# A change to a kernel

A Trainium2 kernel in Tile. Each change is traced through the code before it is run; then its result is given, and at the end why.

## The inputs

From the reference program:

~~~python
kernel_name = 'mk_gnn_preln_d1_gnn_r8_4a04e2'
_drawn_inputs = setup_inputs
def setup_inputs(seed: int=0):
    np.random.seed(seed)
    _w = jnp.asarray
    def _rec_inputs():
        import jax
        import jax.numpy as jnp
        _gk = jax.random.key(seed)
        x = -0.0003713 + 1 * jax.random.normal(jax.random.fold_in(_gk, 1), (12500, 128), jnp.float32)
        src = jax.random.randint(jax.random.fold_in(_gk, 2), (200000,), 0, 12500, jnp.int32)
        dst = jnp.minimum((12500 * jax.random.uniform(jax.random.fold_in(_gk, 3), (200000,)) ** 2.0).astype(jnp.int32), 99999)
        _o = jnp.argsort(dst, stable=True)
        src = src[_o]
        dst = dst[_o]
        edge_type_4 = jax.random.randint(jax.random.fold_in(_gk, 12), (200000,), 0, 4, jnp.int32)
        return (x, src, dst, edge_type_4)
    x, src, dst, edge_type_4 = _rec_inputs()
    def _L0_gnn_setup():
        import jax, jax.numpy as jnp
        import numpy as np
        N_NODES = 12500
        N_EDGES = 75000
        IN_FEATS = 128
        OUT_FEATS = 128
        N_ETYPES = 4
        key = jax.random.key(seed)
        k_x, k_ei, k_et, k_w, k_b = jax.random.split(key, 5)
        x = jax.random.normal(k_x, (N_NODES, IN_FEATS), dtype=jnp.float32)
        edge_index = jax.random.randint(k_ei, (2, N_EDGES), 0, N_NODES, dtype=jnp.int64)
        edge_types = jax.random.randint(k_et, (N_EDGES,), 0, N_ETYPES, dtype=jnp.int64)
        W = jax.random.normal(k_w, (N_ETYPES, IN_FEATS, OUT_FEATS), dtype=jnp.float32) * (1.0 / np.sqrt(IN_FEATS))
        b = jax.random.normal(k_b, (N_ETYPES, OUT_FEATS), dtype=jnp.float32) * 0.01
        return {'x': x, 'edge_index': edge_index, 'edge_types': edge_types, 'W': W, 'b': b}
    _L0_gnn_all = _L0_gnn_setup()
    _L0_gnn_in = {k: v for k, v in _L0_gnn_all.items() if k in ('W', 'b')}
    del _L0_gnn_all
    return {'x': x, 'src': src, 'dst': dst, 'edge_type_4': edge_type_4, 'L0_gnn_W': _L0_gnn_in['W'], 'L0_gnn_b': _L0_gnn_in['b']}
def setup_inputs(seed=0):
    import zlib
    import numpy as np
    out = dict(_drawn_inputs(seed))
    spreads = {}
    factors = {'L0_gnn_b': 2.754}
    for name, (base, spread) in spreads.items():
        noise = np.random.default_rng([zlib.crc32(name.encode()), seed]).standard_normal(out[name].shape)
        drawn = base * np.exp(spread * noise) if base else spread * noise
        out[name] = jnp.asarray(drawn.astype(out[name].dtype))
    for name, factor in factors.items():
        out[name] = (out[name] * factor).astype(out[name].dtype)
    return out
~~~

## The kernel

This version passes the check below. Parts that the changes do not touch are left out, as marked.

~~~python
from contextlib import ExitStack
import concourse.bass as bass
import concourse.tile as tile
from concourse import mybir
from concourse._compat import with_exitstack
from concourse.masks import make_identity
F32 = mybir.dt.float32
BF16 = mybir.dt.bfloat16
F16 = mybir.dt.float16
F8 = mybir.dt.float8e4
I32 = mybir.dt.int32
U16 = mybir.dt.uint16
AF = mybir.ActivationFunctionType
ALU = mybir.AluOpType
AX = mybir.AxisListType
PSUM = bass.MemoryType.PSUM
DRAM = bass.MemoryType.DRAM
DVE = mybir.EngineType.DVE
P = 128
EPS = 1e-5
XG = 8
G = 16
SG = 4
WIN = 32
LEAD = 2
ROOM = 6
C0 = 496
VBMAX = 112
MANY = 16
HB = 4
# ... lines 31 to 37 stand in the diff
    ctx: ExitStack,
    tc: tile.TileContext,
    x: bass.AP,
    src: bass.AP,
    dst: bass.AP,
    etype: bass.AP,
    w: bass.AP,
    b: bass.AP,
    out: bass.AP,
):
    nc = tc.nc
    N, D = x.shape
    E = src.shape[0]
    NT, _, DO = w.shape
    assert D == P and DO == P
    NW = -(-N // P)
    T = -(-E // P)
    TB = -(-T // P)
    NFULL = E // P
    REST = E - NFULL * P
    D3 = 3 * D
    N3 = 3 * NT
    assert NT * WIN == P
    DENSE = -(-C0 // P)
    E0 = C0 * P
    TM = T - C0
    BM = -(-TM // P)
    assert C0 % 16 == 0 and C0 <= NFULL
    q = E0 / E
    ND = int(N * q**2 + 5 * 2 * q * N * (q * (1 - q) / E) ** 0.5) // 8 * 8 + 8
    caps = []
    for d in range(ND):
        many = E * (((d + 1) / N) ** 0.5 - (d / N) ** 0.5)
        caps.append(max(1, -(-int(many + 6 * many**0.5) // P)))
    levels = [sum(c > k for c in caps) for k in range(max(caps))]
    starts_of = [sum(levels[:k]) for k in range(len(levels) + 1)]
    NS = starts_of[-1]
    ends_in = [12, 8, 4, 3]
    FULL = (TM - sum(ends_in)) // G
    def window_of(c):
        m = min((c - C0) // G, FULL)
        end = (C0 + (m + 1) * G if m < FULL else T) * P / E
        a_node = E * ((end**2 + 1 / N) ** 0.5 - end)
        return next((n for n in range(8, WIN, 2) if (n - 1) * a_node > P + 5 * P**0.5), WIN)
    NDT = -(-ND // P)
    PAIRS = next(
# ... lines 84 to 91 left out
    VB = VBMAX
# ... lines 93 to 103 left out
    def slots_of(u):
        if u[0] is not None and u[0][0] == 0 and u[0][1] >= PAIRS:
            return [(u[0][1], None)]
        got = []
        for v, by in zip(u, (1.0, 256.0)):
# ... lines 109 to 120 left out
    def rows_of(j):
        return min(P, N - j * P)
    def load_nodes(t, j0, j1):
        n = j1 - j0
        if j1 <= NL:
            nc.sync.dma_start(t[:, :n, :], bass.AP(x.tensor, x.offset + j0 * D, [[NW * D, P], [D, n], [1, D]]))
        else:
            rows = x[: (P - 1) * NW, :].rearrange("(p j) d -> p j d", j=NW)
            nc.sync.dma_start(t[: P - 16, :n, :], rows[: P - 16, j0:j1, :])
            nc.sync.dma_start(t[P - 16 : P - 1, :n, :], rows[P - 16 :, j0:j1, :])
            nc.sync.dma_start(t[P - 1 :, :n, :], x[:n, :].rearrange("(p j) d -> p j d", p=1))
    def edge_rows(t, a, c0, c1, rest):
        full = min(c1, NFULL)
        nb = (full - c0) // P
        left = full - c0 - nb * P
        if left or full < c1:
            nc.vector.memset(t[:, nb, :], rest)
            if left:
                rows = a[(c0 + nb * P) * P : full * P].rearrange("(p e) -> p e", e=P)
                even = left // 16 * 16
                for p0, p1 in ((0, even), (even, left)):
                    if p1 > p0:
                        nc.sync.dma_start(t[p0:p1, nb, :], rows[p0:p1])
            if full < c1 and REST:
                nc.sync.dma_start(t[left : left + 1, nb, :REST], a[NFULL * P :].rearrange("(p e) -> p e", p=1))
        if nb:
            nc.sync.dma_start(
                t[:, :nb, :], a[c0 * P : (c0 + nb * P) * P].rearrange("(b p e) -> p b e", p=P, e=P)
            )
    const = ctx.enter_context(tc.tile_pool(name="const", bufs=1))
    dram = ctx.enter_context(tc.tile_pool(name="dram", bufs=1, space=DRAM))
    htab = dram.tile([P * NW, D3], BF16, name="htab")
    sums = dram.tile([NW * P + 2 * P, DO], F32, name="sums")
    srcT = const.tile([P, TURN, P], I32, name="srcT")
    keyT = const.tile([P, TURN, P], F32, name="keyT")
    brow = const.tile([1, TM], I32, name="brow")
    head = const.tile([P, BM], F32, name="head")
    ring = const.tile([P, RING + WIN], F32, name="ring")
    acc = const.tile([P, NDT * P], F32, name="acc")
    wsb = const.tile([P, NT, DO], F32, name="wsb")
    b12 = const.tile([N3, DO], BF16, name="b12")
# ... lines 162 to 168 stand in the diff
    s_ps = mid.enter_context(tc.tile_pool(name="s_ps", bufs=2, space=PSUM))
    y_ps = mid.enter_context(tc.tile_pool(name="y_ps", bufs=1, space=PSUM))
    a_ps = mid.enter_context(tc.tile_pool(name="a_ps", bufs=1, space=PSUM))
    early = ExitStack()
    whats = ExitStack()
    wpool = whats.enter_context(tc.tile_pool(name="what", bufs=1))
    prep = early.enter_context(tc.tile_pool(name="prep", bufs=1))
    npool = early.enter_context(tc.tile_pool(name="nodes", bufs=2))
    aheads = early.enter_context(tc.tile_pool(name="aheads", bufs=4))
    ident = const.tile([P, P], F32, name="ident")
    make_identity(nc, ident)
    ends = const.tile([P, BM, 2], F32, name="ends")
    row_i = const.tile([P, BM], I32, name="row_i")
    nc.gpsimd.iota(row_i, pattern=[[P, BM]], base=0, channel_multiplier=1)
    rowf = const.tile([P, BM], F32, name="rowf")
    nc.vector.tensor_copy(rowf, row_i)
    span = const.tile([P, BM], F32, name="span")
    more = const.tile([P, BM], F32, name="more")
    nc.vector.memset(span, float(window_of(C0)))
    for m in range(G, TM, G):
        wider = window_of(C0 + m) - window_of(C0 + m - G)
        if wider:
            nc.vector.tensor_scalar(more, rowf, m - 0.5, float(wider), ALU.is_gt, ALU.mult)
            nc.vector.tensor_add(span, span, more)
    QB = max(2, DENSE)
    def prep_edges(m0, m1, prep, QB):
        n = m1 - m0
        c0, c1 = C0 + m0 * P, min(C0 + m1 * P, T)
        si = prep.tile([P, QB, P], I32, name="si")
        edge_rows(si, src, c0, c1, 0)
        ty = prep.tile([P, QB, P], I32, name="ty")
        edge_rows(ty, etype, c0, c1, NT)
        di = prep.tile([P, QB, P], I32, name="di")
        edge_rows(di, dst, c0, c1, N - 1)
        if c1 > NFULL and REST:
            r = (NFULL - c0) % P
            nc.sync.dma_start(
                di[r : r + 1, n - 1, REST:], dst[E - (P - REST) :].rearrange("(p e) -> p e", p=1)
            )
        sf = prep.tile([P, QB, P], F32, name="sf")
        nc.vector.tensor_copy(sf[:, :n], si[:, :n])
        pg = x_ps.tile([P, QB, P], F32, name="pt")
        for q in range(n):
            nc.tensor.transpose(pg[:, q, :], sf[:, q, :], ident)
        nc.scalar.copy(srcT[:, m0 % TURN : m0 % TURN + n, :], pg[:, :n, :])
        nc.vector.tensor_copy(head[:, m0:m1], di[:, :n, 0])
        rel = prep.tile([P, QB, P], F32, name="si")
        for q in range(n):
            nc.vector.tensor_scalar(rel[:, q, :], di[:, q, :], head[:, m0 + q : m0 + q + 1], None, ALU.subtract)
        key = prep.tile([P, QB, P], F32, name="sf")
        for q in range(n):
            nc.vector.scalar_tensor_tensor(
                key[:, q, :], ty[:, q, :], span[:, m0 + q : m0 + q + 1], rel[:, q, :], op0=ALU.mult, op1=ALU.add
            )
        pk = x_ps.tile([P, QB, P], F32, name="pt")
        for q in range(n):
            nc.tensor.transpose(pk[:, q, :], key[:, q, :], ident)
        nc.scalar.copy(keyT[:, m0 % TURN : m0 % TURN + n, :], pk[:, :n, :])
# ... lines 227 to 232 stand in the diff
    prep_edges(0, 1, prep, QB)
    first1 = const.tile([P, DENSE], F32, name="first1")
    what = wpool.tile([P, 3, DENSE, P], F16, name="what")
    def prep_dense():
        si = prep.tile([P, QB, P], I32, name="si")
        edge_rows(si, src, 0, C0, 0)
        ty = prep.tile([P, QB, P], I32, name="ty")
        edge_rows(ty, etype, 0, C0, 0)
        di = prep.tile([P, QB, P], I32, name="di")
        edge_rows(di, dst, 0, C0, -1)
        n = slice(0, DENSE)
        nc.vector.tensor_single_scalar(first1, di[:, n, 0], 1.0, op=ALU.add)
        if C0 % P:
            nc.vector.tensor_scalar(
                first1[:, DENSE - 1 :], first1[:, DENSE - 1 :], past[:, 0:1], None, ALU.add
            )
        nc.vector.tensor_scalar(what[:, 0], di[:, n], 1.0, 2047.0, ALU.add, ALU.min)
        lo = prep.tile([P, QB, P], I32, name="sf")
        nc.vector.tensor_single_scalar(lo[:, n], si[:, n], float(-(-(1 << 16) // NW)), op=ALU.mult)
        nc.vector.tensor_single_scalar(lo[:, n], lo[:, n], 16, op=ALU.arith_shift_right)
        bk = prep.tile([P, QB, P], F32, name="rel")
        nc.vector.scalar_tensor_tensor(bk[:, n], lo[:, n], float(-NW), si[:, n], op0=ALU.mult, op1=ALU.add)
        over = prep.tile([P, QB, P], F32, name="key")
        nc.vector.tensor_single_scalar(over[:, n], bk[:, n], -0.5, op=ALU.is_lt)
        nc.vector.tensor_sub(what[:, 1], lo[:, n], over[:, n])
        nc.vector.scalar_tensor_tensor(bk[:, n], over[:, n], float(NW), bk[:, n], op0=ALU.mult, op1=ALU.add)
        nc.vector.tensor_scalar(over[:, n], ty[:, n], 1.0, float(P), ALU.add, ALU.mult)
        nc.vector.scalar_tensor_tensor(
            what[:, 2], bk[:, n], float(NT * P), over[:, n], op0=ALU.mult, op1=ALU.add
        )
    iota_i = prep.tile([P, P], I32, name="iota_i")
    nc.gpsimd.iota(iota_i, pattern=[[1, P]], base=0, channel_multiplier=0)
    iota_b = const.tile([P, P], BF16, name="iota_b")
    nc.vector.tensor_copy(iota_b, iota_i)
    iota_d = prep.tile([P, NB], I32, name="iota_d", bufs=1)
    nc.gpsimd.iota(iota_d, pattern=[[1, NB]], base=1, channel_multiplier=0)
    cidx_i = const.tile([P, DENSE], I32, name="cidx_i")
# ... lines 270 to 299 left out
    def stats(xt, n, r, what, tag):
# ... lines 301 to 309 left out
        nc.vector.scalar_tensor_tensor(
            var[:r, :n], var[:r, :n], 0.25 * D, var[:r, :n], op0=ALU.mult, op1=ALU.mult
        )
        nc.vector.tensor_tensor(var[:r, :n], var[:r, :n], sums2[:r, :n, 1], ALU.add)
        nc.scalar.activation(rstd[:r, :n], var[:r, :n], AF.Sqrt, bias=eps[:r], scale=1.0 / D)
        nc.vector.reciprocal(rstd[:r, :n], rstd[:r, :n])
        nc.vector.scalar_tensor_tensor(
            nmr[:r, :n], sums2[:r, :n, 0], -0.5, rstd[:r, :n], op0=ALU.mult, op1=ALU.mult
        )
        return rstd, nmr
    def normalize(xt, h, n, r, of):
        rstd, nmr = of
        for k in range(n):
            nc.scalar.activation(h(k), xt(k), AF.Relu, bias=nmr[:r, k : k + 1], scale=rstd[:r, k : k + 1])
    seen_x = {}
    def look(j0, j1, r):
        xt = npool.tile([P, XG, D], F32, name="xt", bufs=10)
        load_nodes(xt, j0, j1)
        seen_x[j0] = xt, stats(lambda k: xt[:r, k, :], j1 - j0, r, aheads, "t")
    tabling = []
    def table(j0, j1, r):
        n = j1 - j0
        xt, of = seen_x.pop(j0)
        h = npool.tile([P, XG, D], F32, name="h")
        h3 = npool.tile([P, XG, 3, D], BF16, name="h3")
        normalize(lambda k: xt[:r, k, :], lambda k: h[:r, k, :], n, r, of)
        nc.scalar.copy(h3[:r, :n, 0, :], h[:r, :n, :])
        yield True
        nc.vector.tensor_sub(h[:r, :n, :], h[:r, :n, :], h3[:r, :n, 0, :])
        nc.scalar.copy(h3[:r, :n, 1, :], h[:r, :n, :])
        yield True
        nc.vector.tensor_sub(h3[:r, :n, 2, :], h[:r, :n, :], h3[:r, :n, 1, :])
        nc.sync.dma_start(
            htab.rearrange("(p j) f -> p j f", j=NW)[:, j0:j1, :], h3[:, :n].rearrange("p j c d -> p j (c d)")
        )
    def table_steps():
        for t in list(tabling):
            if next(t, None) is None:
                tabling.remove(t)
    tables = []
    for j0, j1 in ((0, NL), (NL, NW)):
        for j in range(j0, j1, XG):
# ... lines 352 to 383 stand in the diff
        for t in range(NT):
            nc.tensor.matmul(
                pc[t * CG : (t + 1) * CG, :g, :], three, ohv[:, :g, t, :], start=True, stop=True, tile_position=(0, t * CG)
            )
        cnt = spool.tile([P, G * WIN], BF16, name="cnt")[:, : G * win].rearrange("p (g n) -> p g n", g=G)
        nc.scalar.copy(cnt[:, :g], pc[:, :g])
        for i0 in range(0, g, SG):
            i1 = min(i0 + SG, g)
# ... lines 392 to 422 stand in the diff
        xt = outp.tile([P, OT, D], F32, name="xo")
        if nf:
            nc.sync.dma_start(xt[:, :nf, :], x[j0 * P : (j0 + nf) * P, :].rearrange("(j p) d -> p j d", p=P))
        if j0 + nf < j1:
            r = rows_of(j1 - 1)
            nc.sync.dma_start(xt[:r, nf, :], x[(j1 - 1) * P :, :])
        return xt
    def leave(j0, j1, of, c0):
        nf = min(j1, N // P) - j0
        xt = seen_out.pop(j0) if j0 in seen_out else fetch(j0, j1)
        pt = x_ps.tile([P, OT, DO], F32, name="pt")
        for j in range(j0, j1):
# ... lines 435 to 460 stand in the diff
        jb = min(ja + OT, NW, (ja * P // RING + 1) * RING // P)
        flushes.append((ja, jb, 0))
    assert NDT * P <= RING - 512
    def due(jb):
        q = (min(jb * P, N) / N) ** 0.5
        return T * q + 2 + ROOM * (q * (1 - q) * E) ** 0.5 / P - C0
    flushes = [(ja, jb, due(jb)) for ja, jb, _ in flushes]
    r = TM - sum(ends_in) - FULL * G
    sizes = [G] * FULL + ([r] if r else []) + ends_in
    starts = [sum(sizes[:i]) for i in range(len(sizes))]
    final = len(sizes) - 1
    goes = [
        next((i for i in [*range(1, FULL), final - 1] if starts[i] + sizes[i] >= c), final)
        for ja, _, c in flushes
    ]
    bad = const.tile([P, 5], F32, name="bad")
    def check_chunks():
# ... lines 478 to 480 left out
        for (ja, jb, _), i in zip(flushes, goes):
            if starts[i] + sizes[i] < TM:
                nc.vector.tensor_scalar(
                    step, rowf, starts[i] + sizes[i] - 0.5, (jb - ja) * float(P), ALU.is_gt, ALU.mult
# ... lines 485 to 487 left out
        nc.vector.tensor_sub(low, head, low)
        nc.vector.tensor_reduce(hi[:, 0:1], ends[:, :, 0], AX.X, ALU.max)
        nc.vector.tensor_reduce(hi[:, 1:2], ends[:, :, 1], AX.X, ALU.min)
        nc.vector.tensor_reduce(hi[:, 2:3], low, AX.X, ALU.min)
        nc.vector.tensor_reduce(hi[:, 3:4], low, AX.X, ALU.max)
        nc.vector.tensor_single_scalar(bad[:, 0:1], hi[:, 0:1], -0.5, op=ALU.is_gt)
        nc.vector.tensor_single_scalar(bad[:, 1:3], hi[:, 1:3], -0.5, op=ALU.is_lt)
        nc.vector.tensor_single_scalar(bad[:, 3:4], hi[:, 3:4], RING - WIN + 0.5, op=ALU.is_gt)
    def check_all():
        nc.vector.tensor_single_scalar(bad[:, 4:5], most, MANY + 0.5, op=ALU.is_gt)
        many = const.tile([P, 3], F32, name="many")
        nc.vector.tensor_reduce(many[:, 0:1], bad, AX.X, ALU.add)
        nc.vector.tensor_copy(many[:, 1:2], seen)
        nc.vector.tensor_copy(many[:, 2:3], held)
        pb = x_ps.tile([P, 3], F32, name="pt")
# ... lines 503 to 518 left out
    def make_slots(dix):
        pieces = lambda n: [(a, min(a + 512, n)) for a in range(0, n, 512)]
        d1 = dix.tile([P, NS], F16, name="d1")
# ... lines 522 to 528 left out
        def one_hots(of, by, op, a, z):
            got = []
# ... lines 531 to 535 left out
        def first_chunk(a, z):
            below = one_hots(d1, first1, ALU.is_gt, a, z)
            yield True
            pq = x_ps.tile([P, 512], F32, name="pt")
# ... lines 540 to 543 left out
            yield True
            nc.vector.tensor_scalar(qa[:, a:z], pq[:, : z - a], -1.0, 0.0, ALU.add, ALU.max)
        yield from pipelined(first_chunk(a, z) for a, z in pieces(ND))
        d = 0
        while d < ND:
            e = d
            while e < ND and caps[e] == caps[d]:
                e += 1
            nc.vector.tensor_scalar(nth[:, d:e], d1[:, d:e], 0.0, float(caps[d]), ALU.mult, ALU.add)
            d = e
        nc.vector.tensor_add(nth, nth, qa[:, :ND])
        for k, n in enumerate(levels[1:], 1):
            s = slice(starts_of[k], starts_of[k] + n)
            nc.vector.tensor_single_scalar(qa[:, s], qa[:, :n], float(k), op=ALU.add)
            nc.vector.tensor_copy(d1[:, s], d1[:, :n])
        yield True
        def pick_out(q, a, z, before):
            n = z - a
            sels = one_hots(q, cidx, ALU.is_equal, a, z)
            yield True
            pd = x_ps.tile([P, 512], F32, name="pt")
            pv = x_ps.tile([P, 512], F32, name="pt")
            for j in range(DENSE):
                nc.tensor.matmul(pd[:, :n], what[:, 0, j, :], sels[j][:, :n], start=(j == 0), stop=(j == DENSE - 1))
            for j in range(DENSE):
                for v in (1, 2):
                    nc.tensor.matmul(
                        pv[:, :n],
                        what[:, v, j, :],
                        sels[j][:, :n],
                        start=(j == 0 and v == 1),
                        stop=(j == DENSE - 1 and v == 2),
# ... lines 576 to 582 stand in the diff
            else:
                nc.vector.tensor_mul(packed[:, a:z], pv[:, :n], mask[:, :n])
        jobs = []
        for a, z in pieces(NS):
            jobs.append(pick_out(qa, a, z, False))
            if a < ND:
                jobs.append(pick_out(nth, a, min(z, ND), True))
        yield from pipelined(jobs)
        def unpack(a, z):
# ... lines 592 to 598 stand in the diff
            nc.vector.tensor_single_scalar(hk[:, :n], hk[:, :n], NT - 1, op=ALU.bitwise_and)
            ohs = []
# ... lines 601 to 607 stand in the diff
            yield True
            pn = x_ps.tile([N3, 512], F32, name="pt")
            for t in range(NT):
                nc.tensor.matmul(pn[:, :n], pick_a[:, t, :], ohs[t][:, :n], start=(t == 0), stop=(t == NT - 1))
            nc.scalar.copy(cnt12[:, a:z], pn[:, :n])
        for a, z in pieces(NS):
            yield from unpack(a, z)
            yield True
        one, two = slice(PAIRS, ND, 2), slice(PAIRS + 1, ND, 2)
        nc.vector.tensor_scalar(byT, hkT[:, two], 0.5, 255.0, ALU.is_gt, ALU.mult)
        nc.vector.tensor_single_scalar(byT, byT, 1.0, op=ALU.add)
        for of in (loT, hkT):
            nc.vector.tensor_tensor(of[:, one], of[:, one], of[:, two], ALU.add)
        nc.vector.memset(seen, 0.0)
        nc.vector.tensor_reduce(seen[:N3], cnt12, AX.X, ALU.add)
        for a, z in pieces(ND):
            pn = x_ps.tile([P, 512], F32, name="pt")
            todo = [k for k, n in enumerate(levels) if n > a]
            for k in todo:
                n = min(levels[k], z) - a
                nc.tensor.matmul(
# ... lines 629 to 631 left out
                    start=(k == todo[0]),
                    stop=(k == todo[-1]),
                )
            yield True
            nc.vector.tensor_tensor(acc[:, a:z], acc[:, a:z], pn[:, : z - a], ALU.add)
    def count(vs, counts):
        todo = []
        for i, u in enumerate(units(vs)):
            of = slots_of(u)
            todo += [(i, c, by, n == 0, n == len(of) - 1) for n, (c, by) in enumerate(of)]
        both = sdp.tile([P, VB // 2], F32, name="both", bufs=2)
        for s0 in range(0, len(todo), OB):
            part = todo[s0 : s0 + OB]
            o1 = ohp.tile([P, OB, P], BF16, name="o1")
            o2 = ohp.tile([P, OB, NB], BF16, name="o2")
            for k, (i, s, by, first, last) in enumerate(part):
# ... lines 648 to 654 left out
            for k, (i, s, by, first, last) in enumerate(part):
                if first:
                    pb = x_ps.tile([P, NB], F32, name="pt")
# ... lines 658 to 665 left out
                yield (s0 + k + 1) / len(todo)
        n = len(vs) // 2
        bi = sdp.tile([P, VB // 2], I32, name="bi")
        nc.vector.tensor_copy(bi[:, :n], both[:, :n])
        bb = sdp.tile([P, 2, VB // 2], I32, name="bb")
        nc.vector.tensor_single_scalar(bb[:, 0, :n], bi[:, :n], 255, op=ALU.bitwise_and)
        nc.vector.tensor_single_scalar(bb[:, 1, :n], bi[:, :n], 8, op=ALU.arith_shift_right)
        bf = sdp.tile([P, 2, VB // 2], F32, name="bf")
        nc.vector.tensor_copy(bf[:, :, :n], bb[:, :, :n])
        top = sdp.tile([P, 2], F32, name="top")
        nc.vector.tensor_reduce(top[:, 0:1], bf[:, :, :n], AX.XY, ALU.max)
        nc.vector.tensor_reduce(top[:, 1:2], bf[:, :, :n], AX.XY, ALU.add)
        nc.vector.tensor_max(most, most, top[:, 0:1])
        nc.vector.tensor_add(held, held, top[:, 1:2])
    def multiply(vs, counts):
        nv = len(vs)
        counts = counts.bitcast(F8)
        pa = a_ps.tile([P, VB * NT], F32, name="pa")
        for j0 in range(0, NW, HB):
            j1 = min(j0 + HB, NW)
            hs = hsp.tile([P, HB, D3], BF16, name="hs")
            nc.sync.dma_start(hs[:, : j1 - j0, :], htab.rearrange("(p j) f -> p j f", j=NW)[:, j0:j1, :])
            for j in range(j0, j1):
                for c in range(3):
                    nc.tensor.matmul(
                        pa[:, : nv * NT],
                        hs[:, j - j0, c * D : (c + 1) * D],
                        counts[:, j, : nv * NT],
                        start=(j == 0 and c == 0),
                        stop=(j == NW - 1 and c == 2),
                    )
            if j1 < NW:
                yield j1 / NW
        sd = sdp.tile([P, VB // 2, NT, 2], F32, name="sd")
        nc.scalar.activation(
            sd[:, : nv // 2].rearrange("p v t m -> p (v t m)"), pa[:, : nv * NT], AF.Copy, scale=512.0
        )
        py = y_ps.tile([P, VB], F32, name="py")
        for t in range(NT):
            nc.tensor.matmul(py[:, :nv].rearrange("p (v m) -> p v m", m=2), wsb[:, t, :], sd[:, : nv // 2, t, :], start=(t == 0), stop=(t == NT - 1))
        i = 0
        while i < nv:
            if vs[i] is None:
                i += 1
                continue
            k, d = vs[i]
            n = next((m for m in range(1, nv - i) if vs[i + m] != (k, d + m)), nv - i)
            nc.vector.tensor_tensor(acc[:, d : d + n], acc[:, d : d + n], py[:, i : i + n], ALU.add)
            i += n
        yield 1.0
    def columns(gi):
        K = NT * window_of(C0 + starts[gi])
        return sizes[gi] * (3 * max(64, K) + 5 * K)
    def pace(gi, part):
        last = FULL - 1
        if gi >= last:
            return 2.0
        own = [columns(i) for i in range(LEAD, last)]
        a_group = (dense_columns() + sum(own)) / len(own)
        n = gi - LEAD
        if n < 0:
            return 0.0
        return ((n + part) * a_group - sum(own[:n]) - part * own[n]) / dense_columns()
    def dense_columns():
        return NSLOTS * float(NB) + sum(len(vs) for vs in batches) * NW * 3.0 * NT
    def dense_work():
# ... lines 732 to 736 left out
        before = None
        for vs in batches + [None]:
            steps = {}
            now = None
            if vs:
                now = vs, dense.tile([P, NW, VB // 2 * NT], U16, name="counts")
                steps[count(*now)] = sum(len(slots_of(u)) for u in units(vs)) * (a_slot if before else alone_slot)
            if before:
                steps[multiply(*before)] = len(before[0]) * a_node
            done = {st: 0.0 for st in steps}
            while done:
                st = min(done, key=done.get)
                part = next(st, None)
# ... lines 750 to 758 left out
    held = const.tile([P, 1], F32, name="held")
    for t in (most, held):
        nc.vector.memset(t, 0.0)
    slots = mid.enter_context(tc.tile_pool(name="slots", bufs=1, side="right"))
    loT = slots.tile([P, NS], F32, name="loT")
    hkT = slots.tile([P, NS], F32, name="hkT")
    byT = slots.tile([P, (ND - PAIRS) // 2], F32, name="byT")
    building = ExitStack()
    dix = building.enter_context(tc.tile_pool(name="dix", bufs=1, side="right"))
    to_slots = make_slots(dix)
    work = None
    dense_out = False
    checked = False
    spent = 0.0
# ... lines 773 to 779 left out
    with nc.allow_non_contiguous_dma(reason="one element per chunk"):
# ... lines 781 to 793 left out
    while tabling:
        table_steps()
    prep_dense()
    for t in (ring, acc):
        nc.scalar.copy(t, zero.to_broadcast(list(t.shape)))
    for m in range(0, TM, TM // 2 + 1):
        part = brow[:, m : min(m + TM // 2 + 1, TM)]
        over = prep.tile([1, TM // 2 + 1], I32, name="over")[:, : part.shape[1]]
        nc.vector.tensor_single_scalar(over, part, RING.bit_length() - 1, op=ALU.arith_shift_right)
        nc.vector.scalar_tensor_tensor(part, over, -float(RING), part, op0=ALU.mult, op1=ALU.add)
        nc.vector.tensor_scalar(part, part, 0.0, float(RING - 1), ALU.max, ALU.min)
    part12 = prep.tile([N3, 3], F32, name="part12")
    nc.vector.tensor_reduce(part12, ident[:N3, :N3].rearrange("p (c t) -> p c t", c=3), AX.X, ALU.add)
    bs = prep.tile([N3, DO], F32, name="bs")
    for c in range(3):
        bh = prep.tile([N3, DO], BF16, name="bh")
        nc.vector.tensor_copy(bh, bf)
        if c == 0:
            nc.vector.tensor_scalar(bs, bh, part12[:, 0:1], None, ALU.mult)
        else:
            nc.vector.scalar_tensor_tensor(bs, bh, part12[:, c : c + 1], bs, op0=ALU.mult, op1=ALU.add)
# ... lines 815 to 819 left out
        for c in range(3):
            k = c * NT + t
            nc.sync.dma_start(b128[t * CG + c : t * CG + c + 1, :], b12[k : k + 1, :])
    for _ in to_slots:
        pass
    prep_edges(1, 3, prep, QB)
    early.close()
    building.close()
    whats.close()
    outp = mid.enter_context(tc.tile_pool(name="outp", bufs=2))
    later = mid.enter_context(tc.tile_pool(name="later", bufs=1))
    counting = mid.enter_context(ExitStack())
    dense = counting.enter_context(tc.tile_pool(name="dense", bufs=2))
    sdp = counting.enter_context(tc.tile_pool(name="sdp", bufs=1))
# ... lines 834 to 854 stand in the diff
            counting.close()
            leaves = [(ja, min(ja + OT, NDT)) for ja in range(0, NDT, OT)]
            late = [(ja, jb) for (ja, jb, _), i in zip(flushes, goes) if i >= gi]
# ... lines 858 to 881 stand in the diff
    with tc.If(rv > 0):
        with tc.tile_pool(name="slow", bufs=1) as slow, tc.tile_pool(name="slow_ps", bufs=1, space=PSUM) as slow_ps:
            zero = slow.tile([P, DO], F32, name="zero")
            nc.vector.memset(zero, 0.0)
            for j in range(NW + 2):
                nc.sync.dma_start(sums[j * P : (j + 1) * P, :], zero)
            bsb = slow.tile([P, NT, DO], F32, name="bsb")
            nc.sync.dma_start(bsb.rearrange("p t o -> p (t o)"), b.rearrange("t o -> (t o)").partition_broadcast(P))
            part_i = slow.tile([P, 1], I32, name="part_i")
            nc.gpsimd.iota(part_i, pattern=[[0, 1]], base=NW * P + P, channel_multiplier=1)
            part_f = slow.tile([P, 1], F32, name="part_f")
            nc.vector.tensor_copy(part_f, part_i)
            before = slow.tile([P, P], F32, name="before")
            nc.gpsimd.affine_select(
# ... lines 896 to 900 left out
            for of, to, rest in ((src, srcS, 0), (dst, dstT, 0), (etype, typT, NT)):
                for q in range(TB):
                    ei = slow.tile([P, 1, P], I32, name="ei")
                    edge_rows(ei, of, q * P, min((q + 1) * P, T), rest)
                    ef = slow.tile([P, P], F32, name="ef")
                    nc.vector.tensor_copy(ef, ei[:, 0, :])
                    pq = slow_ps.tile([P, P], F32, name="pd")
                    nc.tensor.transpose(pq, ef, ident)
                    nc.vector.tensor_copy(to[:, q, :], pq)
# ... lines 910 to 912 left out
            with tc.For_i(0, T, 1) as t:
                d1 = slow.tile([P, 1], F32, name="d1")
                nc.vector.tensor_copy(d1, dstf[:, bass.ds(t, 1)])
                g1 = slow.tile([P, 1], I32, name="g1")
                nc.vector.tensor_copy(g1, srcs[:, bass.ds(t, 1)])
                tf = slow.tile([P, 1], F32, name="tf")
                nc.vector.tensor_copy(tf, typf[:, bass.ds(t, 1)])
                h3 = slow.tile([P, D3], BF16, name="h3")
                nc.gpsimd.indirect_dma_start(
# ... lines 922 to 926 left out
                pd = slow_ps.tile([P, P], F32, name="pd")
# ... lines 928 to 934 left out
                mm = slow.tile([P, DO], F32, name="mm")
# ... lines 936 to 940 left out
                row = slow.tile([P, 1], I32, name="row")
                nc.vector.tensor_copy(row, d1)
                got = slow.tile([P, DO], F32, name="got")
# ... lines 944 to 946 left out
                pe = slow_ps.tile([P, P], F32, name="pd")
# ... lines 948 to 950 left out
                later = slow.tile([P, P], F32, name="later")
# ... lines 952 to 959 left out
                to = slow.tile([P, 1], I32, name="to")
# ... lines 961 to 971 left out
                xo = slow.tile([P, D], F32, name="xo")
# ... lines 973 to 976 left out
def kernel(**inputs):
# ... lines 978 to 982 left out
    for name in _INS:
        a = _np.ascontiguousarray(inputs[name])
        arrays[f"in_{name}_dram"] = a
        args.append(
            nc.dram_tensor(f"in_{name}_dram", a.shape, mybir.dt.from_np(a.dtype), kind="ExternalInput").ap()
        )
    shape = inputs["x"].shape
    args.append(nc.dram_tensor("out_0_dram", shape, F32, kind="ExternalOutput").ap())
# ... lines 991 to 994 left out
~~~

## The check

Each version is built for the chip and then run in the instruction-level simulator with its race detector on. The run must end, and the outputs must be finite and agree with the reference within bounds. A version can fail by a data race, a semaphore race, a deadlock, NaN or inf, wrong values, a read of memory that it has not written, or a refusal by the build. The simulator fills memory that was never written with NaN and refuses most reads of bytes that still belong to an earlier tile. Tile gives a tile its slot at its first write; tiles of one tag take their slots in the order in which the code first writes them, while other ready work may be reordered; a deadlock over slots is found when the kernel is built.

## Change 1, to the kernel above

~~~diff
--- before.py
+++ after.py
@@ -31,7 +31,8 @@
 OB = 4
 RING = 2048
 OT = 4
-HG = 4
+HG = 2
+SOON = 12
 TURN = 4
 @with_exitstack
 def kernel_body(
@@ -162,7 +163,7 @@
     b128 = const.tile([P, DO], BF16, name="b128")
     flag = const.tile([P, 1], I32, name="flag")
     mid = ExitStack()
-    hpool = mid.enter_context(tc.tile_pool(name="rows", bufs=10))
+    hpool = mid.enter_context(tc.tile_pool(name="rows", bufs=20))
     opool = mid.enter_context(tc.tile_pool(name="onehots", bufs=2))
     spool = mid.enter_context(tc.tile_pool(name="typed", bufs=2))
     x_ps = mid.enter_context(tc.tile_pool(name="x_ps", bufs=4, space=PSUM))
@@ -227,6 +228,36 @@
         nc.vector.tensor_reduce(ends[:, m0:m1, 0], rel[:, :n], AX.X, ALU.max)
         nc.vector.tensor_sub(ends[:, m0:m1, 0], ends[:, m0:m1, 0], span[:, m0:m1])
         nc.vector.tensor_reduce(ends[:, m0:m1, 1], rel[:, :n], AX.X, ALU.min)
+    def prep_steps(m, prep):
+        c0, c1 = C0 + m * P, min(C0 + (m + 1) * P, T)
+        got = []
+        for name, of, rest in (("si", src, 0), ("ty", etype, NT), ("di", dst, N - 1)):
+            t = prep.tile([P, 1, P], I32, name=name)
+            edge_rows(t, of, c0, c1, rest)
+            got.append(t)
+        si, ty, di = got
+        if c1 > NFULL and REST:
+            r = (NFULL - c0) % P
+            nc.sync.dma_start(di[r : r + 1, 0, REST:], dst[E - (P - REST) :].rearrange("(p e) -> p e", p=1))
+        yield 0
+        sf = prep.tile([P, 1, P], F32, name="sf")
+        nc.vector.tensor_copy(sf, si)
+        nc.vector.tensor_copy(head[:, m : m + 1], di[:, :, 0])
+        rel = prep.tile([P, 1, P], F32, name="si")
+        nc.vector.tensor_scalar(rel[:, 0, :], di[:, 0, :], head[:, m : m + 1], None, ALU.subtract)
+        key = prep.tile([P, 1, P], F32, name="di")
+        nc.vector.scalar_tensor_tensor(
+            key[:, 0, :], ty[:, 0, :], span[:, m : m + 1], rel[:, 0, :], op0=ALU.mult, op1=ALU.add
+        )
+        nc.vector.tensor_reduce(ends[:, m : m + 1, 0], rel, AX.X, ALU.max)
+        nc.vector.tensor_sub(ends[:, m : m + 1, 0], ends[:, m : m + 1, 0], span[:, m : m + 1])
+        nc.vector.tensor_reduce(ends[:, m : m + 1, 1], rel, AX.X, ALU.min)
+        yield 1
+        pg = x_ps.tile([P, 2, P], F32, name="pt")
+        nc.tensor.transpose(pg[:, 0, :], sf[:, 0, :], ident)
+        nc.tensor.transpose(pg[:, 1, :], key[:, 0, :], ident)
+        nc.scalar.copy(srcT[:, m % TURN, :], pg[:, 0, :])
+        nc.scalar.copy(keyT[:, m % TURN, :], pg[:, 1, :])
     warm = const.tile([1, 1], F32, name="warm")
     nc.vector.memset(warm, 0.0)
     nc.scalar.copy(warm, warm)
@@ -352,32 +383,42 @@
             tables.append((j, min(j + XG, j1), P))
     srcf = srcT.rearrange("p b e -> p (b e)")
     keyf = keyT.rearrange("p b e -> p (b e)")
+    marks = []
+    gates = []
     def gather(t0, g):
         got = []
         for h0 in range(0, g, HG):
             hm = hpool.tile([P, HG * D3], BF16, name="hm")
             for i in range(h0, min(h0 + HG, g)):
-                nc.gpsimd.indirect_dma_start(
+                at = (t0 + i) % (TURN * P)
+                one = nc.gpsimd.indirect_dma_start(
                     out=hm[:, (i - h0) * D3 : (i - h0 + 1) * D3],
                     out_offset=None,
                     in_=htab,
-                    in_offset=bass.IndirectOffsetOnAxis(ap=srcf[:, (t0 + i) % (TURN * P) : (t0 + i) % (TURN * P) + 1], axis=0),
+                    in_offset=bass.IndirectOffsetOnAxis(ap=srcf[:, at : at + 1], axis=0),
                 )
+                if i == h0 and gates and t0 + i >= SOON:
+                    tc.add_manual_dep(
+                        one.ins,
+                        gates.pop(0).name,
+                        mybir.DependencyInfo(mybir.DependencyClass.Sync, mybir.DependencyReason.DATA),
+                        reason="the first rows come while the slots are made, not ahead of them",
+                    )
             got.append(hm)
         return lambda i, c: got[i // HG][:, (i % HG * 3 + c) * D : (i % HG * 3 + c + 1) * D]
-    waiting = []
+    KM = NT * window_of(T - 1)
+    def one_hots_of(t0, g):
+        K = NT * window_of(C0 + t0)
+        oh = opool.tile([P, G, KM], BF16, name="oh")[:, :, :K]
+        def make(i):
+            at = (t0 + i) % (TURN * P)
+            nc.vector.tensor_scalar(oh[:, i, :], iota_b[:, :K], keyf[:, at : at + 1], None, ALU.is_equal)
+        return oh, [lambda i=i: make(i) for i in range(g)]
+    adds = []
     flushing = []
-    KM = NT * window_of(T - 1)
-    def sum_up(t0, g, rows, last):
+    def sum_up(t0, g, rows, oh, last):
         win = window_of(C0 + t0)
         K = NT * win
-        while waiting:
-            waiting.pop()()
-        oh = opool.tile([P, G, KM], BF16, name="oh")[:, :, :K]
-        for i in range(g):
-            nc.vector.tensor_scalar(
-                oh[:, i, :], iota_b[:, :K], keyf[:, (t0 + i) % (TURN * P) : (t0 + i) % (TURN * P) + 1], None, ALU.is_equal
-            )
         sb = spool.tile([P, G * KM], F32, name="sb")[:, : G * K].rearrange("p (g t n) -> p g t n", g=G, t=NT)
         ohv = oh.rearrange("p g (t n) -> p g t n", t=NT)
         pc = s_ps.tile([P, G * WIN], F32, name="ps")[:, : G * win].rearrange("p (g n) -> p g n", g=G)
@@ -392,31 +433,30 @@
             ps = s_ps.tile([P, SG, P], F32, name="ps")[:, :, :K]
             for i in range(i0, i1):
                 for c in range(3):
-                    mm = nc.tensor.matmul(ps[:, i - i0, :], rows(i, c), oh[:, i, :], start=(c == 0), stop=(c == 2))
+                    nc.tensor.matmul(ps[:, i - i0, :], rows(i, c), oh[:, i, :], start=(c == 0), stop=(c == 2))
+                if i % HG and i + 1 < i1:
+                    yield (i + 1) / g
             nc.scalar.copy(sb[:, i0:i1].rearrange("p g t n -> p g (t n)"), ps[:, : i1 - i0, :])
-            yield i1 / g, mm.ins
-        while flushing:
-            put_out(*flushing.pop(0))
+            yield i1 / g
         py = (x_ps.tile([P, G * WIN], F32, name="pt") if last else y_ps.tile([P, G * WIN], F32, name="py"))[:, : G * win].rearrange("p (g n) -> p g n", g=G)
         nc.tensor.matmul(py[:, :g, :], b128, cnt[:, :g, :], start=True, stop=False)
         for t in range(NT):
-            mm = nc.tensor.matmul(py[:, :g, :], wsb[:, t, :], sb[:, :g, t, :], start=False, stop=(t == NT - 1))
-        def add_up():
-            _, at = nc.values_load_multi_w_load_instructions(
-                brow[0:1, t0 : t0 + g],
-                engines=[DVE],
-                min_val=0,
-                max_val=RING - 1,
-                skip_runtime_bounds_check_because="the row is clamped to this range on the chip",
-            )
-            for i in range(g):
-                to = ring[:, bass.ds(at[i], win)]
-                nc.vector.tensor_tensor(to, to, py[:, i, :], ALU.add)
-        if t0 + g == TM:
-            waiting.append(add_up)
-        else:
-            add_up()
-        yield 1, mm.ins
+            nc.tensor.matmul(py[:, :g, :], wsb[:, t, :], sb[:, :g, t, :], start=False, stop=(t == NT - 1))
+        at = []
+        def add(i):
+            if not at:
+                at.extend(
+                    nc.values_load_multi_w_load_instructions(
+                        brow[0:1, t0 : t0 + g],
+                        engines=[DVE],
+                        min_val=0,
+                        max_val=RING - 1,
+                        skip_runtime_bounds_check_because="the row is clamped to this range on the chip",
+                    )[1]
+                )
+            to = ring[:, bass.ds(at[i], win)]
+            nc.vector.tensor_tensor(to, to, py[:, i, :], ALU.add)
+        adds.extend(lambda i=i: add(i) for i in range(g))
     seen_out = {}
     def fetch(j0, j1):
         nf = min(j1, N // P) - j0
@@ -435,26 +475,28 @@
             r = rows_of(j)
             k = c0 + (j - j0) * P
             nc.tensor.transpose(pt[:r, j - j0, :], of[:, k : k + r], ident)
-        for r, a0, a1 in ((P, 0, nf), (rows_of(j1 - 1), nf, j1 - j0)):
-            if a1 > a0:
-                nc.vector.tensor_add(xt[:r, a0:a1, :], pt[:r, a0:a1, :], xt[:r, a0:a1, :])
-        if nf:
-            nc.sync.dma_start(out[j0 * P : (j0 + nf) * P, :].rearrange("(j p) d -> p j d", p=P), xt[:, :nf, :])
-        if j0 + nf < j1:
-            nc.sync.dma_start(out[(j1 - 1) * P :, :], xt[: rows_of(j1 - 1), nf, :])
+        def rest():
+            for r, a0, a1 in ((P, 0, nf), (rows_of(j1 - 1), nf, j1 - j0)):
+                if a1 > a0:
+                    nc.vector.tensor_add(xt[:r, a0:a1, :], pt[:r, a0:a1, :], xt[:r, a0:a1, :])
+            if nf:
+                nc.sync.dma_start(out[j0 * P : (j0 + nf) * P, :].rearrange("(j p) d -> p j d", p=P), xt[:, :nf, :])
+            if j0 + nf < j1:
+                nc.sync.dma_start(out[(j1 - 1) * P :, :], xt[: rows_of(j1 - 1), nf, :])
+        return rest
     def put_out(j0, j1, again):
         c0 = j0 * P % RING
         n = (j1 - j0) * P
-        if j0 == 0:
-            nc.vector.tensor_tensor(acc, acc, ring[:, :n], ALU.add)
-        else:
-            leave(j0, j1, ring, c0)
-        if again:
-            nc.vector.memset(ring[:, c0 : c0 + n], 0.0)
-        if c0 + n == RING:
-            nc.vector.tensor_tensor(ring[:, :WIN], ring[:, :WIN], ring[:, RING:], ALU.add)
+        rest = leave(j0, j1, ring, c0) if j0 else lambda: nc.vector.tensor_tensor(acc, acc, ring[:, :n], ALU.add)
+        def end():
+            rest()
             if again:
-                nc.vector.memset(ring[:, RING:], 0.0)
+                nc.vector.memset(ring[:, c0 : c0 + n], 0.0)
+            if c0 + n == RING:
+                nc.vector.tensor_tensor(ring[:, :WIN], ring[:, :WIN], ring[:, RING:], ALU.add)
+                if again:
+                    nc.vector.memset(ring[:, RING:], 0.0)
+        return end
     flushes = [(0, NDT, 0)]
     while flushes[-1][1] < NW:
         ja = flushes[-1][1]
@@ -576,7 +618,7 @@
                     )
             yield True
             mask = dix.tile([P, 512], F32, name="mask")
-            nc.vector.tensor_tensor(mask[:, :n], pd[:, :n], d1[:, a:z], ALU.is_equal)
+            marks.append(nc.vector.tensor_tensor(mask[:, :n], pd[:, :n], d1[:, a:z], ALU.is_equal).ins)
             if before:
                 nc.vector.tensor_mul(mask[:, :n], pv[:, :n], mask[:, :n])
                 nc.vector.tensor_add(packed[:, a:z], packed[:, a:z], mask[:, :n])
@@ -592,7 +634,7 @@
             n = z - a
             hk = dix.tile([P, 512], I32, name="hk")
             nc.vector.tensor_single_scalar(hk[:, :n], packed[:, a:z], 7, op=ALU.arith_shift_right)
-            nc.vector.tensor_copy(hkT[:, a:z], hk[:, :n])
+            marks.append(nc.vector.tensor_copy(hkT[:, a:z], hk[:, :n]).ins)
             nc.vector.scalar_tensor_tensor(
                 loT[:, a:z], hkT[:, a:z], float(-P), packed[:, a:z], op0=ALU.mult, op1=ALU.add
             )
@@ -601,7 +643,7 @@
             for t in range(NT):
                 is_t = dix.tile([P, 512], BF16, name="sel", bufs=2 * DENSE)
                 if t < NT - 1:
-                    nc.vector.tensor_single_scalar(is_t[:, :n], hk[:, :n], t + 1.0, op=ALU.is_equal)
+                    marks.append(nc.vector.tensor_single_scalar(is_t[:, :n], hk[:, :n], t + 1.0, op=ALU.is_equal).ins)
                 else:
                     nc.vector.tensor_single_scalar(is_t[:, :n], hkT[:, a:z], 0.5, op=ALU.is_gt)
                 ohs.append(is_t)
@@ -834,21 +876,47 @@
     ohp = counting.enter_context(tc.tile_pool(name="ohp", bufs=2))
     hsp = counting.enter_context(tc.tile_pool(name="hsp", bufs=4))
     work = dense_work()
+    n = 20 - SOON // HG
+    gates.extend(marks[i * len(marks) // n] for i in range(n))
+    steps = []
+    ending = []
+    leaving = []
+    rows = gather(0, G)
+    oh, made = one_hots_of(0, G)
+    for m in made:
+        m()
+    ordered = ExitStack()
+    ordered.enter_context(tc.manual_schedule(engines={mybir.EngineType.PE, DVE, mybir.EngineType.Activation}))
     for gi, (t0, g) in enumerate(zip(starts, sizes)):
-        rows = gather(t0, g)
         q = (t0 + 8 * G) // P
         if (t0 + 8 * G) % P < G and 3 <= q < BM:
-            prep_edges(q, q + 1, later, 1)
-        behind = ExitStack()
-        if gi >= FULL:
-            behind.enter_context(tc.issue_after(mm))
-        for part, mm in sum_up(t0, g, rows, gi >= FULL):
-            with tc.issue_after(mm):
-                while work and spent < pace(gi, part):
-                    spent = next(work, None)
-                    if spent is None:
-                        work = None
-        behind.close()
+            steps = [prep_steps(q, later)]
+        side = ending + adds
+        ending, adds[:] = [], []
+        now = rows, oh
+        if steps:
+            side.append(lambda of=steps[0]: next(of, None))
+        if gi < final:
+            rows = gather(starts[gi + 1], sizes[gi + 1])
+            oh, made = one_hots_of(starts[gi + 1], sizes[gi + 1])
+            side += made
+        if flushing:
+            for of in flushing:
+                side.append(lambda of=of: ending.append(put_out(*of)))
+            flushing.clear()
+        todo = len(side)
+        parts = -(-g // HG)
+        for j, part in enumerate(sum_up(t0, g, *now, gi >= FULL)):
+            while work and spent < pace(gi, part):
+                spent = next(work, None)
+                if spent is None:
+                    work = None
+            while side and len(side) > todo * (parts - 1 - j) // parts:
+                side.pop(0)()
+            for _ in range(2):
+                if leaving:
+                    leaving.pop(0)()
+        assert not side
         if work is None and not dense_out:
             dense_out = True
             assert goes[0] < gi
@@ -858,24 +926,33 @@
             outp = mid.enter_context(tc.tile_pool(name="outs", bufs=len(leaves + late)))
             for ja, jb in leaves + late:
                 seen_out[ja] = fetch(ja, jb)
+            second = []
             for ja, jb in leaves:
-                leave(ja, jb, acc, ja * P)
+                leaving.append(lambda ja=ja, jb=jb: second.append(leave(ja, jb, acc, ja * P)))
+                if len(leaving) > 1:
+                    leaving.append(lambda: second.pop(0)())
+            leaving.append(lambda: second.pop(0)())
         for (ja, jb, _), i in zip(flushes, goes):
             if i == gi < final - 1:
                 flushing.append((ja, jb, True))
         if gi == final:
+            for l in leaving:
+                l()
+            assert not ending and not flushing
             for ahead in (True, False):
                 for (ja, jb, _), i in zip(flushes, goes):
                     if i >= final - 1 and (i < final) == ahead:
-                        put_out(ja, jb, False)
-                while waiting:
-                    waiting.pop()()
+                        put_out(ja, jb, False)()
+                for add in adds:
+                    add()
+                adds.clear()
         if gi == FULL - 3:
             assert q == BM - 1
             check_chunks()
         if dense_out and not checked:
             checked = True
             check_all()
+    ordered.close()
     assert dense_out and checked
     mid.close()
     rv = nc.values_load(flag[0:1, 0:1], min_val=0, max_val=1)
~~~

### Trace

1. The diff in order.
- Constants: `HG` 4→2, new `SOON = 12`.
- `hpool`: bufs 10→20, tag `hm`.
- New `prep_steps(m, prep)`: tags `si`, `ty`, `di`, `sf` of its pool, PSUM tag `pt` of `x_ps`; writes `srcT`, `keyT`, `head`, `ends`.
- `gather`: a manual dependency on entries of `gates`.
- `one_hots_of`: tag `oh`, split into one closure per chunk.
- `sum_up`: takes `oh`, yields more often, and puts the ring additions into the list `adds`.
- `leave`, `put_out`: return a closure for their DVE part.
- `pick_out`, `unpack`: append instructions to `marks`.
- Main loop: PE, DVE and Activation under `tc.manual_schedule`; side work spread over the parts; `leaving` spread too.

2. `rows` space: before, 10 × 4 × 384 × 2 = 30720 bytes a partition; now 20 × 2 × 384 × 2 = 30720. No growth.

3. Sizes: T = 1563 and C0 = 496, so TM = 1067. `ends_in` sums to 27, FULL = 1040 // 16 = 65, r = 0. There are 69 groups, `final` = 68. BM = 9.

4. `hm` slots: can a gather one group ahead run out? A group has 8 tiles of two chunks. Two groups take 16 of 20. Group 2's tiles 0..3 take the last four, and its tile 4 waits for group 0's tile 0, whose matmuls are emitted in trip 0 before `gather` of group 2 is called in trip 1. Closed by emission order.

5. Gates: n = 20 − 12 // 2 = 14. Tiles 6 and 7 of group 0, eight of group 1 and four of group 2 take 14. Each gate is an instruction already emitted by `to_slots`, and no mark consumes a gather. No cycle here.

6. `oh` slots: bufs=2. In trip 1 `oh` of group 2 needs the slot of group 0, whose readers (pc and ps matmuls) all stand in trip 0. Group 1 holds the other slot. Fits.

7. `prep_steps`: does `rel` under tag `si` destroy `si` before its read? `nc.vector.tensor_copy(sf, si)` stands first, then `rel` is written. `key` under tag `di` follows the last read of `di` by `rel`. Both are ordered on DVE by program order plus Tile's slot release. `sf` and `key` live into the next trip, and the next chunk block comes eight groups later. For q = 3 the steps run in trips 16, 17, 18 (t0 = 256), while its chunks begin at 384, group 24, gathered in trip 23. For q = 8, t0 = 896, trips 56..58, before `check_chunks()` at gi = 62. Written in time.

8. Part count: for g = 16 the generator yields after i = 1 (2 < 4), then at `i1`, so 8 times, and `parts` = 8. For g = 3 it yields twice and parts = 2. At the last j the bound is 0, so `assert not side` holds.

9. PSUM tag `py`, `bufs=1` in `y_ps`. Two users: `sum_up` and `multiply`, both with `name="py"`. Do they share one slot? Banks: `x_ps` 4, `s_ps` 2, `a_ps` 1 leave exactly one of 8 (the Trainium skill's PSUM page gives 8 banks of 2 KiB per partition). Two tags would need nine, and the earlier version builds, so the two share one bank.

10. Who releases `py` of `sum_up`? Before, `add_up()` ran directly after the four matmuls, so every reader was emitted before any further `work`. Now `adds.extend(lambda i=i: add(i) for i in range(g))` only queues the 16 readers. They are emitted in the next trip through `side = ending + adds`.

11. When are they emitted? Middle trip, `ending` empty, no prep step: side = 16 adds + 16 one-hots = 32. After part j the list is cut to 32 × (7 − j) // 8: 28, 24, 20, 16, ... Four pops a part, so the last add of the previous group is emitted after part 3. The `while work and spent < pace(gi, part)` loop comes before the pops at each part. Work at parts 0, 1, 2 and 3 is thus emitted while some adds of the previous `py` are still missing from the instruction streams.

12. Can `multiply` reach its tail there? Its tail emits, on PE, four matmuls into a new `py`, and on DVE `nc.vector.tensor_tensor(acc[:, d : d + n], acc[:, d : d + n], py[:, i : i + n], ALU.add)`. Suppose it falls at part 0 of group gi. PE order: the `multiply` py matmul needs the slot, which is released only after all 16 adds of group gi − 1. DVE order: the acc addition, which needs that matmul, is emitted ahead of those 16 adds. With PE and DVE both in `manual_schedule`, neither engine may move an instruction forward: PE waits for the adds, the adds stand behind the acc addition, and that waits for PE. A cycle.

13. Does anything hold the tail back to parts 4..7? `work` is advanced by `pace`, and no printed line tests `adds`. Lines 732 to 736 and 750 to 758 of `dense_work` are left out, but the diff does not change them and `adds` is new, so they cannot know of it. Count the tails: ND is 12500 × 0.1008 ≈ 1260 plus 41, rounded to 1304 nodes. Every batch has at most 112 entries, so about 12 or more batches, each with one `multiply` tail. They are spread over groups 2..63 at whatever part the pace gives. Half of the parts are bad, so avoiding all would need about 12 tails to fall luckily.

14. Other held PSUM: `put_out` in a side closure transposes into `pt` (bufs=4) and its reader `rest` comes first in the next trip's side. `count` takes `pt` in between and releases each soon; three slots remain if slots come from the free pool. The text does not settle whether they rotate strictly, so nothing is claimed from it.

15. Final groups: `sum_up` takes `pt` when `last`, so `py` is not needed there. `pace` is exactly 1.0 at the end of group 63 (62 × a_group − sum(own) = the dense columns), so most of the work ends before group 64. No help for earlier tails.

16. Weighing: slots of `hm`, `oh` and the prep tags close. The single `py` bank, with its readers deferred past another user of the bank under fixed PE and DVE order, gives a cycle as soon as one `multiply` tail lands in the first half of a group's parts. About twelve tails make that nearly sure. The forecast is a deadlock over slots found at build time, ahead of any numeric result.

Verdict before the run: it deadlocks (chance of passing: 10 in 100).

### Result

The version deadlocked.

~~~text
DeadlockException: Deadlock detected!
Tile ty_9997 (needed by I-9998, InstDMACopy from kernel.py::148) is waiting for a slot of tag 'ty' (without tag= or offset=, a tile's tag is its name) of pool 'later' (bufs=1); all of that tag's slots are held by ty_7020.
Tile xo_9733 (needed by I-9734, InstDMACopy from kernel.py::465) is waiting for a slot of tag 'xo' (without tag= or offset=, a tile's tag is its name) of pool 'outp' (bufs=2); all of that tag's slots are held by xo_6427, xo_8281.
Tile hm_6482 (needed by I-6485, InstDMACopy from kernel.py::394) is waiting for a slot of tag 'hm' (without tag= or offset=, a tile's tag is its name) of pool 'rows' (bufs=20); all of that tag's slots are held by hm_5663, hm_5670, hm_5677, hm_5684, hm_5691, hm_5698, hm_6054, hm_6061, hm_6068, hm_6075, hm_6082, hm_6089, hm_6096, hm_6103, hm_6440, hm_6447, hm_6454, hm_6461, hm_6468, hm_6475.
Tile py_6209 (needed by I-6210, InstMatmult from kernel.py::747) is waiting for a slot of tag 'py' (without tag= or offset=, a tile's tag is its name) of pool 'y_ps' (bufs=1); all of that tag's slots are held by py_6048.
Tile hs_6529 (needed by I-6530, InstDMACopy from kernel.py::729) is waiting for a slot of tag 'hs' (without tag= or offset=, a tile's tag is its name) of pool 'hsp' (bufs=4); all of that tag's slots are held by hs_6264, hs_6305, hs_6358, hs_6410.
If the tiles on a line above must be live at the same time, raise bufs= for their tag or give some of them another tag.
  line 1068, in kernel: with tile.TileContext(nc) as tc:
~~~

## Trying a fix

Steps 9 to 12 found it: py_6209, written by the matmul I-6210 at line 747, is the tail of multiply, and py_6048 is the group's tile whose queued additions stand behind the acc addition. The ty, xo, hm and hs lines follow. The tail needs a bank outside y_ps: its drained pa.

~~~diff
--- before.py
+++ after.py
@@ -743,5 +743,5 @@
             sd[:, : nv // 2].rearrange("p v t m -> p (v t m)"), pa[:, : nv * NT], AF.Copy, scale=512.0
         )
-        py = y_ps.tile([P, VB], F32, name="py")
+        py = a_ps.tile([P, VB], F32, name="pa")
         for t in range(NT):
             nc.tensor.matmul(py[:, :nv].rearrange("p (v m) -> p v m", m=2), wsb[:, t, :], sd[:, : nv // 2, t, :], start=(t == 0), stop=(t == NT - 1))
~~~

The tail now waits only for the Activation copy of pa, emitted just before it, and the next pa waits for acc additions emitted with no yield between. The bank count stays 8 and 448 bytes fit the slot. In y_ps the previous group's additions all precede the next py. Two leaves, one last-group tile and one flush stay within four pt slots. Left-out lines and a hidden value or race fault remain the risk. Chance of passing: 82 in 100.

The patched version passed the check.

The run confirms that the patch cures the fault for the check; no chip ran it. All deferred additions stay. "The tail needs a bank outside y_ps" is too strong: emitting the queued additions before the tail's matmuls would also serve. The patch gives up one overlap: the next batch's first `pa` matmul must wait for the previous tail's `acc` additions.

## Why change 1 failed

The deciding rule is that under a fixed engine order, no reader of a tile may stand, in its engine's order, behind an instruction that waits, directly or through another engine, for the next user of the tile's slot. The rule comes from the code and the message. Before the change, `add_up()` emitted the readers right after the group's matmuls for every group but the last, so no `multiply` tail could come between them; the last group took its tile from `x_ps`. The reused `pa` meets the rule because its reader, the Activation copy, is emitted just before the tail's matmuls.

On a chip. The build stops while the instructions are being ordered, so no program exists and nothing reaches a chip.

The trace in hindsight. Steps 9 to 12 decided it, and they hold. Step 13 rests on left-out lines for the batch limit and for the points where `dense_work` yields; the result settles that a tail did land while additions were queued. Step 14's doubt about deferred `pt` readers is settled only so far that the patched version, which leaves the use of `pt` as the change made it, passes. No second fault showed.

To carry over. When a change defers a PSUM tile's readers into a later trip while engines run under a manual order, list every other user of that pool tag and check whether one can be emitted between the tile's writes and its last reader.
